# A change to a kernel

A Trainium2 kernel in raw Bass. Each change is traced through the code before it is run; then its result is given, and at the end why.

## The inputs

From the reference program:

~~~python
kernel_name = 'mk_macaron_d1_jaxref_r2_a18db4'
~~~

The reference program's inputs, by name, type and shape:

~~~text
L0_attn_x: float32 [8, 1024, 512]
L0_attn_Wq: float32 [256, 512]
L0_attn_Wk: float32 [256, 512]
L0_attn_Wv: float32 [512, 512]
L0_attn_Wog: float32 [512, 512]
L0_attn_Wi: float32 [8, 512]
L0_attn_bi: float32 [8]
L0_attn_Wf: float32 [8, 512]
L0_attn_bf: float32 [8]
L0_attn_ln_w: float32 [512]
L0_attn_ln_b: float32 [512]
L0_attn_Wout: float32 [512, 512]
L0_ffn_U1: float32 [512, 128]
L0_ffn_V1: float32 [128, 2048]
L0_ffn_b1: float32 [2048]
L0_ffn_U2: float32 [2048, 128]
L0_ffn_V2: float32 [128, 512]
L0_ffn_b2: float32 [512]
~~~

## The kernel

This version passes the check below. Parts that the changes do not touch are left out, as marked.

~~~python
from contextlib import ExitStack
import concourse.bass as bass
from concourse import mybir
P = 128
F32 = mybir.dt.float32
F32R = mybir.dt.float32r
ALU = mybir.AluOpType
ACT = mybir.ActivationFunctionType
LN_EPS = 1e-5
CELL_EPS = 1e-6
CAP = 15.0
class At:
    def __init__(self, pair, offset):
        self.pair, self.offset = pair, offset
    def __add__(self, k):
        return At(self.pair, self.offset + k)
    @property
    def parity(self):
        return self.offset % 2
    def count(self, per_step, more=0):
        return self.pair * (2 * per_step) + (self.offset * per_step + more)
    def turn(self):
        return self.pair + self.offset // 2
def as_f32(ap):
    return ap.bitcast(F32)
class Handover:
# ... lines 27 to 31 left out
    def load(self, sp, view):
        for i in range(2):
            sp.dma_start(self.x[:, 2 * i:2 * i + 2], view[:, 2 * i:2 * i + 2]).then_inc(self.loaded[i], 16)
# ... lines 35 to 47 left out
class Staging:
# ... lines 49 to 59 left out
    def behind(self, k, column=None):
        column = self.sources[k].shape[1] - 1 if column is None else column
# ... lines 62 to 70 left out
    def high(self, act, i):
        k, cols = self.parts[i]
        act.wait_ge(self.loaded[i % self.SLOTS], 16 * (i // self.SLOTS + 1))
        self.nc.scalar.activation(self.place[k][0][:, cols], self.slot(i), ACT.Copy, scale=0.5 if k in self.halved else 1.0)\
            .then_inc(self.rounded, 1)
        if i + self.AHEAD < len(self.parts):
            self.load(act, i + self.AHEAD)
    def low(self, dve, i):
        k, cols = self.parts[i]
        dve.wait_ge(self.rounded, i + 1)
        self.nc.vector.scalar_tensor_tensor(self.place[k][1][:, cols], self.slot(i), 0.5 if k in self.halved else 1.0,
                                            as_f32(self.place[k][0][:, cols]), ALU.mult, ALU.subtract).then_inc(self.split, 1)
def ffn_phase(nc, name, x_in, x_out, weights, staging, this, following, next_view, beside, stored, stored_before, at_act_end):
    T, D = x_in.shape
    TOK = 512
    TILES = TOK // P
    KD = D // P
    FT = staging.sources[f"{name} V1"].shape[1] // P
    NB = T // TOK
    RING = 4
    LAG = 3
    NORM_AT = 5
    TURN_AT = (10, 12, 13, 15)
# ... lines 94 to 99 stand in the diff
    with ExitStack() as ctx:
        def sb(label, shape, dt=F32):
            return ctx.enter_context(nc.sbuf_tensor(f"{name}_{label}", shape, dt))
        def sem(label):
            return ctx.enter_context(nc.semaphore(f"{name}_{label}"))
        x_slot = (this.x, sb("x_odd", [P, TILES, D]))
        xb = sb("xb", [P, 2, TILES, D])
        xn = sb("xn", [P, TILES, D])
        xt_hi = sb("xt_hi", [P, KD, TOK], F32R)
        xt_lo = sb("xt_lo", [P, KD, TOK], F32R)
        y_out = weights["out_buffer"]
        p_hi, p_lo = sb("p_hi", [P, TOK], F32R), sb("p_lo", [P, TOK], F32R)
        q_hi, q_lo = sb("q_hi", [P, TOK], F32R), sb("q_lo", [P, TOK], F32R)
        h_hi, h_lo = sb("h_hi", [P, RING, TOK], F32R), sb("h_lo", [P, RING, TOK], F32R)
        stats = sb("stats", [P, TILES, 6])
        mv = sb("mv", [P, TILES, 2])
        veps = sb("veps", [P, TILES])
        rstd = sb("rstd", [P, TILES])
        to_bank = [ctx.enter_context(nc.psum_tensor(f"{name}_to{i}", [P, 512], F32)) for i in range(2)]
        p_bank = ctx.enter_context(nc.psum_tensor(f"{name}_pb", [P, TOK], F32))
        q_bank = ctx.enter_context(nc.psum_tensor(f"{name}_qb", [P, TOK], F32))
        h_bank = [ctx.enter_context(nc.psum_tensor(f"{name}_hb{i}", [P, TOK], F32)) for i in range(RING)]
        loaded = [sem("loaded0"), sem("loaded1")]
        stats_raw, stats_done, veps_done, rstd_done = sem("stats_raw"), sem("stats_done"), sem("veps_done"), sem("rstd_done")
        xn_done, xb_done = sem("xn_done"), sem("xb_done")
        turned, xt_hi_done, xt_lo_done = sem("turned"), sem("xt_hi_done"), sem("xt_lo_done")
        p_done, p_hi_done, p_lo_done = sem("p_done"), sem("p_hi_done"), sem("p_lo_done")
        h_done, gelu_done, h_hi_done, h_lo_done = sem("h_done"), sem("gelu_done"), sem("h_hi_done"), sem("h_lo_done")
        h_used, q_hi_done, q_lo_done = sem("h_used"), sem("q_hi_done"), sem("q_lo_done")
        o_done, y_done = sem("o_done"), sem("y_done")
        (u1_hi, u1_lo), (v1_hi, v1_lo), (u2_hi, u2_lo), (v2_hi, v2_lo) = (staging.place[f"{name} {k}"] for k in ("U1", "V1", "U2", "V2"))
        split_here = beside is not None
        FIRST_PARTS = 3
        OWN_AT = [(0, 0), (0, 2), (0, 3), (0, 5), (0, 7), (0, 9), (0, 11)]
        BESIDE_AT = [(1, 0), (1, 3), (1, 12), (NB - 2, 0), (NB - 2, 3), (NB - 2, 9), (NB - 2, 12),
                     (NB - 1, 1), (NB - 1, 3), (NB - 1, 6), (NB - 1, 8), (NB - 1, 10), (NB - 1, 12)]
# ... lines 136 to 138 left out
        def steps(eng, front, step):
            front(At(0, 0))
            step(At(0, 0), 0, True, True, True)
            step(At(0, 1), 1, False, True, True)
            with eng.Fori(0, NB // 2 - 2) as pair:
                for u in (2, 3):
                    step(At(pair, u), None, False, True, True)
            step(At(0, NB - 2), NB - 2, False, True, False)
            step(At(0, NB - 1), NB - 1, False, False, False)
        @block.sync
        def _(sp):
            def part(n, view):
                i = n.pair * 2 + n.offset
                return view[bass.ds(i, 1)].rearrange("a p j d -> (a p) j d")
            def load(n):
                sp.dma_start(x_slot[n.parity][:, :, :], part(n, src)).then_inc(loaded[n.parity], 16)
            def load_behind(n):
                sp.wait_ge(xn_done, n.count(TILES, TILES))
                sp.wait_ge(xb_done, n.count(TILES, TILES))
                load(n + 2)
            def store(n):
                sp.wait_ge(y_done, n.count(TILES, TILES))
                sp.dma_start(part(n, dst), y_out[:, :, :]).then_inc(stored, 16)
            load(At(0, 1))
            if stored_before is not None:
                sp.wait_ge(*stored_before)
            load_behind(At(0, 0))
            if split_here:
                for to, source in weights["late_rows"]:
                    sp.dma_start(to, source).then_inc(weights["late_loaded"], 16)
            load_behind(At(0, 1))
            with sp.Fori(0, NB // 2 - 2) as pair:
                for u in range(2):
                    store(At(pair, u))
                    load_behind(At(pair, u + 2))
            if following is not None:
                sp.wait_ge(xn_done, (NB - 1) * TILES)
# ... lines 176 to 185 stand in the diff
                pool.wait_ge(stats_done, (n + -1).count(TILES, TILES))
                nc.gpsimd.tensor_tensor(veps[:, :], mv[:, :, 1], weights["ln_eps"][:, 0:TILES], ALU.add).then_inc(veps_done, 1)
                pool.wait_ge(veps_done, (n + -1).count(1, 1))
                nc.gpsimd.tensor_tensor(rstd[:, :], veps[:, :], minus_half[:, 0:TILES], ALU.pow).then_inc(rstd_done, 1)
                if not first:
                    pool.wait_ge(y_done, (n + -1).count(TILES))
                with_bias(n)
            def with_bias(n):
# ... lines 194 to 199 stand in the diff
                for u in (2, 3):
                    front(At(pair, u))
            if following is not None:
                following.deviation(nc, pool)
        @block.scalar
        def _(act):
            def turn(n, k):
                act.wait_ge(turned, n.count(KD, k + 1))
                nc.scalar.activation(xt_hi[:, k], to_bank[k % 2][:, :], ACT.Copy).then_inc(xt_hi_done, 1)
            def p_evac(n):
                act.wait_ge(p_done, n.count(1, 1))
                nc.scalar.activation(p_hi[:, :], p_bank[:, :], ACT.Copy).then_inc(p_hi_done, 1)
            def front(n):
                if split_here:
                    staging.high(act, 0)
                for t in range(KD):
                    turn(n, t)
                if split_here:
                    staging.high(act, 1)
                p_evac(n)
                if split_here:
                    staging.high(act, 2)
            def step(n, number, first, ahead, stats_ahead):
                for j in range(FT):
                    bank = h_bank[j % RING]
                    act.wait_ge(h_done, n.count(FT, j + 1))
# ... lines 226 to 229 left out
                    nc.scalar.activation(h_hi[:, j % RING], bank[:, :], ACT.Copy).then_inc(h_hi_done, 1)
                    if ahead and j - 1 in TURN_AT:
                        turn(n + 1, TURN_AT.index(j - 1))
                    if split_here and (number, j) in OWN_AT:
                        staging.high(act, FIRST_PARTS + OWN_AT.index((number, j)))
                    if split_here and (number, j) in BESIDE_AT:
                        staging.high(act, beside_from + BESIDE_AT.index((number, j)))
                if ahead:
                    turn(n + 1, KD - 1)
                    p_evac(n + 1)
                act.wait_ge(h_used, n.count(FT, FT))
                nc.scalar.activation(q_hi[:, :], q_bank[:, :], ACT.Copy).then_inc(q_hi_done, 1)
            steps(act, front, step)
            at_act_end()
        @block.vector
        def _(dve):
            def tile_stats(n, j):
                if j == 0:
                    dve.wait_ge(loaded[n.parity], (n.turn() + n.parity) * 16)
                nc.vector.bn_stats(stats[:, j], x_slot[n.parity][:, j]).then_inc(stats_raw, 1)
            def tile_moments(j):
                nc.vector.bn_aggr(mv[:, j], stats[:, j]).then_inc(stats_done, 1)
            def tile_norm(n, j):
# ... lines 253 to 255 left out
                nc.vector.tensor_scalar(xn[:, j], x_slot[n.parity][:, j], mv[:, j, 0:1], rstd[:, j:j + 1],
                                        ALU.subtract, ALU.mult).then_inc(xn_done, 1)
            def turn(n, k):
                dve.wait_ge(xt_hi_done, n.count(KD, k + 1))
                nc.vector.tensor_tensor(xt_lo[:, k], to_bank[k % 2][:, :], as_f32(xt_hi[:, k]), ALU.subtract)\
                    .then_inc(xt_lo_done, 1)
            def p_evac(n):
                dve.wait_ge(p_hi_done, n.count(1, 1))
                nc.vector.tensor_tensor(p_lo[:, :], p_bank[:, :], as_f32(p_hi[:, :]), ALU.subtract).then_inc(p_lo_done, 1)
            def residual(n, j):
                if j == 0:
                    dve.wait_ge(xb_done, n.count(TILES, TILES))
                    dve.wait_ge(stored, n.count(16))
                dve.wait_ge(o_done, n.count(TILES, j + 1))
                nc.vector.tensor_tensor(y_out[:, j], to_bank[j % 2][:, :], xb[:, n.parity, j], ALU.add)\
                    .then_inc(y_done, 1)
            def front(n):
                for j in range(TILES):
                    nc.vector.tensor_scalar(xn[:, j], this.x[:, j], this.mv[:, j, 0:1], this.rstd[:, j:j + 1],
                                            ALU.subtract, ALU.mult).then_inc(xn_done, 1)
                if split_here:
                    staging.low(dve, 0)
# ... lines 278 to 281 left out
                if split_here:
                    staging.low(dve, 1)
                next_statistics(n, 1)
                p_evac(n)
                if split_here:
                    staging.low(dve, 2)
# ... lines 288 to 293 left out
            def step(n, number, first, ahead, stats_ahead):
                for j in range(FT):
                    moments_of = STATS_AT.index(j - 1) if stats_ahead and j - 1 in STATS_AT else None
                    if moments_of is not None:
                        dve.wait_ge(stats_raw, (n + 1).count(TILES, moments_of + 1))
                    dve.wait_ge(h_hi_done, n.count(FT, j + 1))
                    nc.vector.tensor_tensor(h_lo[:, j % RING], h_bank[j % RING][:, :], as_f32(h_hi[:, j % RING]), ALU.subtract)\
                        .then_inc(h_lo_done, 1)
                    if moments_of is not None:
# ... lines 303 to 305 left out
                    if ahead and 0 <= j - NORM_AT < TILES:
# ... lines 307 to 310 left out
                        residual(n + -1, O_AT.index(j))
                    if split_here and (number, j) in OWN_AT:
                        staging.low(dve, FIRST_PARTS + OWN_AT.index((number, j)))
                    if split_here and (number, j) in BESIDE_AT:
                        staging.low(dve, beside_from + BESIDE_AT.index((number, j)))
                    if not ahead and following is not None and j == 7:
                        following.statistics(nc, dve)
                if ahead:
# ... lines 319 to 325 stand in the diff
            steps(dve, front, step)
        @block.tensor
        def _(pe):
            def product(out, w_hi, w_lo, m_hi, m_lo, start, stop):
                nc.tensor.matmul(out, w_hi, m_hi, start=start, stop=False)
                nc.tensor.matmul(out, w_lo, m_hi, start=False, stop=False)
                return nc.tensor.matmul(out, w_hi, m_lo, start=False, stop=stop)
            def turn(n, k, first=False):
                if k == 0:
                    pe.wait_ge(xn_done, n.count(TILES, TILES))
                    if not first:
                        pe.wait_ge(y_done, (n + -1).count(TILES))
                if k >= 2:
                    pe.wait_ge(xt_lo_done, n.count(KD, k - 1))
                for j in range(TILES):
                    last = nc.tensor.transpose(to_bank[k % 2][:, j * P:(j + 1) * P], xn[:, j, k * P:(k + 1) * P], ident[:, :])
                last.then_inc(turned, 1)
            def p_product(n):
                pe.wait_ge(p_lo_done, n.count(1))
                for k in range(KD):
                    pe.wait_ge(xt_lo_done, n.count(KD, k + 1))
                    last = product(p_bank[:, :], u1_hi[:, k * P:(k + 1) * P], u1_lo[:, k * P:(k + 1) * P],
                                   xt_hi[:, k], xt_lo[:, k], k == 0, k == KD - 1)
                last.then_inc(p_done, 1)
            def h_product(n, j):
# ... lines 351 to 354 left out
                f = slice(j * P, (j + 1) * P)
                product(h_bank[j % RING][:, :], v1_hi[:, f], v1_lo[:, f], p_hi[:, :], p_lo[:, :], True, True)\
                    .then_inc(h_done, 1)
            def q_product(n, j):
                if j == 0:
                    pe.wait_ge(q_lo_done, n.count(1))
                pe.wait_ge(h_lo_done, n.count(FT, j + 1))
                r = slice(j * P, (j + 1) * P)
                last = product(q_bank[:, :], u2_hi[:, r], u2_lo[:, r], h_hi[:, j % RING], h_lo[:, j % RING],
                               j == 0, j == FT - 1)
                last.then_inc(h_used, 1)
# ... lines 366 to 371 stand in the diff
                    pe.wait_ge(y_done, n.count(TILES, j - 1))
                t = slice(j * P, (j + 1) * P)
                product(to_bank[j % 2][:, :], q_hi[:, t], q_lo[:, t], v2_hi[:, :], v2_lo[:, :], True, True)\
                    .then_inc(o_done, 1)
            def front(n):
                for k in range(KD):
# ... lines 378 to 381 left out
            def step(n, number, first, ahead, stats_ahead):
# ... lines 383 to 399 left out
                if not ahead:
                    for j in range(TILES):
                        o_product(n, j, False)
            steps(pe, front, step)
def mlstm_phase(nc, x_in, x_out, seq, weights, staging, this, following, next_view, stored, stored_before, at_act_end):
    T, D = x_in.shape
    H = 8
    DK, DV = 32, D // H
    DV1 = DV + 1
    C = P
    TOK = 2 * C
    KD = D // P
    G = 2
    HG = H // G
    NS = T // TOK
    GATES = 40
    ROWS = 72
# ... lines 417 to 420 left out
    dst = x_out.rearrange("(n c p) d -> n p c d", p=P, c=2)
    with ExitStack() as ctx:
        def sb(label, shape, dt=F32):
            return ctx.enter_context(nc.sbuf_tensor(f"cell_{label}", shape, dt))
        def sem(label):
            return ctx.enter_context(nc.semaphore(f"cell_{label}"))
        def psum(label, shape):
            return ctx.enter_context(nc.psum_tensor(f"cell_{label}", shape, F32))
# ... lines 429 to 436 left out
        x_res, y_out = weights["out_buffer"][:, 0:2], weights["out_buffer"][:, 2:4]
# ... lines 438 to 443 left out
        q_d = sb("q_d", [P, 2, G, TOK])
        k_t = sb("k_t", [P, G, TOK])
        k_w = sb("k_w", [P, 2, 2, H * DK])
        v1 = sb("v1", [P, 2, 2, H, DV1])
# ... lines 448 to 458 left out
        state_bd = sb("state_bd", [P, G, HG, DV1])
# ... lines 460 to 468 left out
        n_b = psum("n_b", [P, G, 512])
# ... lines 470 to 478 left out
        S = {k: sem(k) for k in names.split()}
# ... lines 480 to 484 left out
        NEXT_PARTS = range(staging.first_of("ffn2 U1"), staging.behind("ffn2 V2"))
# ... lines 486 to 498 left out
        def _(sp):
            def part(n, view):
                return view[bass.ds(n.pair * 2 + n.offset, 1)].rearrange("a p c d -> (a p) c d")
            def load_ln(n):
                sp.dma_start(x_ln[:, n.parity], part(n, src)).then_inc(ln_loaded[n.parity], 16)
            def load_res(n):
                sp.dma_start(x_res[:, :, :], part(n, src)).then_inc(S["res_loaded"], 16)
            def write_parts(n, split, parts, scratch, written):
                sp.wait_ge(S[split], n.count(1, 1))
                sp.dma_start(scratch.rearrange("i p t -> p i t"), as_f32(parts[:, :, :, :]).rearrange("p i g t -> p i (g t)"))\
                    .then_inc(S[written], 16)
            def read_stack(n, order, stack, scratch, written, stacked):
                sp.wait_ge(S[written], n.count(16, 16))
                for i, part in enumerate(order):
                    sp.dma_start(as_f32(stack[i * DK:(i + 1) * DK]).rearrange("p j g t -> p j (g t)"),
                                 scratch[part].rearrange("(j p) t -> p j t", p=DK)).then_inc(S[stacked], 16)
# ... lines 515 to 520 left out
            def spread_d(n):
                sp.wait_ge(S["chain"], n.count(CHAIN, D_SUMMED))
                sp.dma_start(d_scratch, d_sum[:, :]).then_inc(S["d_written"], 16)
                sp.wait_ge(S["d_written"], n.count(16, 16))
                for j in range(HG):
                    sp.dma_start(e_d[j * DK:(j + 1) * DK, n.parity],
                                 d_scratch.rearrange("(g j) t -> j g t", j=HG)[j].partition_broadcast(DK)).then_inc(S["e_d_loaded"], 16)
                sp.dma_start(d_wide[:, :, :].rearrange("p h t -> p (h t)"), d_scratch.rearrange("h t -> (h t)").partition_broadcast(P))\
                    .then_inc(S["d_wide_loaded"], 16)
            def step(n, res, ln):
                if res:
                    write_both(n + 1)
                    spread_d(n + 1)
                    sp.wait_ge(S["s_done"], n.count(4, 4))
                    read_both(n + 1)
                if ln:
                    sp.wait_ge(S["turned"], (n + 1).count(2, 2))
                    load_ln(n + 3)
                sp.wait_ge(S["y_done"], n.count(2, 2))
                sp.dma_start(part(n, dst), y_out[:, :, :]).then_inc(stored, 16)
                if res:
                    load_res(n + 1)
            sp.wait_ge(*stored_before)
            load_res(At(0, 0))
            sp.wait_ge(S["turned"], 2)
            load_ln(At(0, 2))
            spread_d(At(0, 0))
            write_both(At(0, 0))
            read_both(At(0, 0))
            with sp.Fori(0, NS // 2 - 2) as pair:
                for u in range(2):
                    step(At(pair, u), True, True)
            for n in range(NS - 4, NS):
                if n == NS - 2:
                    sp.wait_ge(S["turned"], 2 * NS)
                    sp.wait_ge(stored, 16 * (NS - 2))
                    following.load(sp, next_view)
# ... lines 558 to 563 stand in the diff
            nc.gpsimd.memset(rows[:, :], 0.0).then_inc(S["made"], 1)
            nc.gpsimd.memset(zeros[:, :], 0.0).then_inc(S["made"], 1)
            nc.gpsimd.memset(m_run[:, :], 0.0).then_inc(S["made"], 1)
            nc.gpsimd.memset(keep_m[:, :], 0.0).then_inc(S["made"], 1)
            nc.gpsimd.memset(keep_c[:, :], 0.0).then_inc(S["made"], 1)
            def x_rstd(n):
                pool.wait_ge(S["stats_done"], (n + -2).count(2, 2))
# ... lines 571 to 579 left out
            def spread(n, c):
                if c == 0:
                    pool.wait_ge(S["n_done"], n.count(2, c + 1))
                else:
                    pool.wait_ge(S["ho_done"], n.count(2, 2))
                if c == 1 and n.parity == 1:
                    pool.wait_ge(S["keep_c_done"], n.turn() + 1)
                for g in range(G):
                    pool.wait_ge(S["c_done"], n.count(4, 2 * c + g + 1))
                    nc.gpsimd.tensor_tensor(state_bd[:, g], state[:, g].unsqueeze(1).broadcast_to([P, HG, DV1]),
                                            head_mask[:, :].unsqueeze(2).broadcast_to([P, HG, DV1]), ALU.mult)\
                        .then_inc(S["bd_done"], 1)
# ... lines 592 to 614 left out
        def _(act):
            def turn(n, first=False):
                if not first:
                    act.wait_ge(S["og_mm"], n.count(2))
                for b in range(2):
                    act.wait_ge(S["turned"], n.count(2, b + 1))
                    nc.scalar.activation(xt_hi[:, 2 * b:2 * b + 2], xt_bank[b][:, :], ACT.Copy).then_inc(S["xt_hi_done"], 1)
# ... lines 622 to 627 left out
            def q_evac(n):
                act.wait_ge(S["q_mm"], n.count(1, 1))
                nc.scalar.activation(q_s[:, :], wb[0][:, :], ACT.Copy, scale=QK_SCALE).then_inc(S["q_done"], 1)
            def q_round(n):
                act.wait_ge(S["q_done"], n.count(1, 1))
                act.wait_ge(S["q_written"], n.count(16))
                nc.scalar.activation(q_parts[:, 0], q_s[:, :, :], ACT.Copy).then_inc(S["q_hi_done"], 1)
            def k_evac(n):
                act.wait_ge(S["k_mm"], n.count(1, 1))
                act.wait_ge(S["k_written"], n.count(16))
                nc.scalar.activation(k_parts[:, 0], wb[1][:, :], ACT.Copy).then_inc(S["k_hi_done"], 1)
                nc.scalar.activation(k_t[:, :, :], wb[1][:, :], ACT.Copy).then_inc(S["k_done"], 1)
# ... lines 640 to 647 left out
            def og_finish(n, c):
                act.wait_ge(S["og_tanh_done"], n.count(2, c + 1))
                nc.scalar.activation(og[:, :], og[:, :], ACT.Copy, scale=0.5, bias=0.5).then_inc(S["og_done"], 1)
            def e_cols(n):
                act.wait_ge(S["cols_done"], n.count(1, 1))
                nc.scalar.activation(e_last[:, :, :], cols[:, n.parity, :, 64:72], ACT.Exp).then_inc(S["e_cols_done"], 1)
                nc.scalar.activation(e_m[:, n.parity], cols[:, n.parity, :, 32:40], ACT.Exp, scale=-1.0).then_inc(S["e_cols_done"], 1)
            def e_d_evac(n):
                act.wait_ge(S["e_d_loaded"], n.count(16 * HG, 16 * HG))
                nc.scalar.activation(e_d[:, n.parity], e_d[:, n.parity], ACT.Exp).then_inc(S["e_d_done"], 1)
            def decay_weights(n, c, g):
                act.wait_ge(S["e_done"], n.count(2, g + 1))
                act.wait_ge(S["cols_done"], n.count(1, 1))
                for j in range(HG):
                    r = g * HG + j
                    last = nc.scalar.activation(wt[:, g, j, c], wt[:, g, j, c], ACT.Exp, bias=cols[:, n.parity, c, r:r + 1])
                last.then_inc(S["wt_done"], 1)
            def new_evac(n):
                act.wait_ge(S["new_done"], n.count(1, 1))
                act.wait_ge(S["c_done"], n.count(4))
                nc.scalar.activation(new_part[:, :, :, :], new_bank, ACT.Copy).then_inc(S["new_copied"], 1)
            def hot_evac(n, c):
                act.wait_ge(S["hot_mm"], n.count(2, c + 1))
                nc.scalar.activation(hot_hi[:, :, :], wb[c][:, :], ACT.Copy).then_inc(S["hot_hi_done"], 1)
            def front(n):
# ... lines 673 to 683 left out
                v_evac(n, 1)
                turn(n + 1)
                og_evac(n, 1)
                og_finish(n, 1)
                e_d_evac(n)
                new_evac(n)
                gate_tanh(n + 1)
# ... lines 691 to 712 stand in the diff
                if ahead:
                    v_evac(n + 1, 0)
                    og_evac(n + 1, 0)
                    e_cols(n + 1)
                    og_finish(n + 1, 0)
                    v_evac(n + 1, 1)
                    e_d_evac(n + 1)
                hot_evac(n, 0)
# ... lines 721 to 727 stand in the diff
                if ahead:
                    og_evac(n + 1, 1)
                    og_finish(n + 1, 1)
                hot_evac(n, 1)
                if ln_ahead:
                    gate_tanh(n + 2)
            steps(act, front, step)
            at_act_end()
        @block.vector
        def _(dve):
            def x_stats(n):
                dve.wait_ge(ln_loaded[n.parity], n.turn() * 16)
                for j in range(2):
                    nc.vector.bn_stats(stats[:, j], x_ln[:, n.parity, j]).then_inc(S["stats_raw"], 1)
# ... lines 742 to 745 left out
            def x_norm(n):
                dve.wait_ge(S["rstd_done"], (n + -2).count(1, 1))
                for j in range(2):
                    nc.vector.tensor_scalar(x_ln[:, n.parity, j], x_ln[:, n.parity, j], mv[:, j, 0:1], rstd[:, j:j + 1],
                                            ALU.subtract, ALU.mult).then_inc(S["xn_done"], 1)
            def turn(n):
                for b in range(2):
                    dve.wait_ge(S["xt_hi_done"], n.count(2, b + 1))
                    ks = slice(2 * b, 2 * b + 2)
                    nc.vector.tensor_tensor(xt_lo[:, ks], xt_bank[b][:, :], as_f32(xt_hi[:, ks]), ALU.subtract)\
                        .then_inc(S["xt_lo_done"], 1)
            def gate_chain(n):
# ... lines 758 to 762 left out
                f, i, m, m_prev = gate[:, 0], gate[:, 1], m_run[:, 1:TOK + 1], m_run[:, 0:TOK]
# ... lines 764 to 781 left out
                for c in range(2):
                    t = slice(c * C, (c + 1) * C)
                    last = (c + 1) * C - 1
# ... lines 785 to 791 left out
            def q_low(n):
                dve.wait_ge(S["q_hi_done"], n.count(1, 1))
                nc.vector.tensor_tensor(q_parts[:, 1], q_s[:, :, :], as_f32(q_parts[:, 0]), ALU.subtract).then_inc(S["q_lo_done"], 1)
# ... lines 795 to 806 left out
            def q_decayed(n):
                dve.wait_ge(S["e_d_done"], n.count(1, 1))
                dve.wait_ge(S["q_done"], n.count(1, 1))
                nc.vector.tensor_tensor(q_d[:, n.parity], q_s[:, :], e_d[:, n.parity], ALU.mult).then_inc(S["q_d_done"], 1)
            def exponents(n, g):
                dve.wait_ge(S["d_wide_loaded"], n.count(16, 16))
                nc.vector.tensor_tensor(wt[:, g].rearrange("p j c t -> p (j c) t"),
                                        d_wide[:, g * HG:(g + 1) * HG].rearrange("p j (c t) -> p (j c) t", c=2),
                                        mask[:, :].unsqueeze(1).broadcast_to([P, 2 * HG, C]), ALU.add).then_inc(S["e_done"], 1)
            def attend(n, c, g):
                dve.wait_ge(S["wt_done"], n.count(4, 2 * c + g + 1))
                dve.wait_ge(S["s_done"], n.count(4, 2 * c + g + 1))
                nc.vector.tensor_tensor(a[:, g].rearrange("p (j t) -> p j t", j=HG), s_b[:, :].rearrange("p (j t) -> p j t", j=HG),
                                        wt[:, g, :, c], ALU.mult).then_inc(S["a_done"], 1)
            def normalise(n, c):
                dve.wait_ge(S["n_done"], n.count(2, c + 1))
                dve.wait_ge(S["e_cols_done"], n.count(2, 2))
                num = n_b[:, :, 0:HG * DV1].rearrange("p g (h e) -> p g h e", e=DV1)
                qn = num[:, :, :, DV]
                nc.vector.scalar_tensor_tensor(den[:, :, :], qn, -1.0, e_m[:, n.parity, c].rearrange("p (g h) -> p g h", g=G),
                                               ALU.mult, ALU.max).then_inc(S["den_step"], 1)
                dve.wait_ge(S["den_step"], n.count(8, 4 * c + 1))
                nc.vector.tensor_tensor(den[:, :, :], qn, den[:, :, :], ALU.max).then_inc(S["den_step"], 1)
                dve.wait_ge(S["den_step"], n.count(8, 4 * c + 2))
                nc.vector.tensor_scalar(den[:, :, :], den[:, :, :], CELL_EPS, None, ALU.add).then_inc(S["den_step"], 1)
                dve.wait_ge(S["den_step"], n.count(8, 4 * c + 3))
                nc.vector.reciprocal(rden[:, :, :], den[:, :, :]).then_inc(S["den_step"], 1)
                dve.wait_ge(S["den_step"], n.count(8, 4 * c + 4))
                nc.vector.tensor_tensor(h[:, :].rearrange("p (g h e) -> p g h e", g=G, e=DV), num[:, :, :, 0:DV],
                                        rden[:, :, :].unsqueeze(3).broadcast_to([P, G, HG, DV]), ALU.mult)\
                    .then_inc(S["h_done"], 1)
            def update_state(n, c):
                if c == 0:
                    dve.wait_ge(S["new_copied"], n.count(1, 1))
                    dve.wait_ge(S["bd_done"], n.count(4))
                else:
                    dve.wait_ge(S["bd_done"], n.count(4, 2))
                for g in range(G):
                    last = (c + 1) * C - 1
# ... lines 846 to 853 left out
            def h_statistics(n, c):
                dve.wait_ge(S["h_done"], n.count(2, c + 1))
# ... lines 856 to 859 left out
            def gated(n, c):
                dve.wait_ge(S["h_stats_done"], n.count(2, c + 1))
                dve.wait_ge(S["ogw_done"], n.count(4, 2 * c + 2))
                nc.vector.scalar_tensor_tensor(h[:, :], h[:, :], h_mv[:, 0:1], ogw[:, c], ALU.subtract, ALU.mult)\
# ... lines 864 to 868 left out
            def hot_evac(n, c):
                dve.wait_ge(S["hot_hi_done"], n.count(2, c + 1))
                nc.vector.tensor_tensor(hot_lo[:, :, :], wb[c][:, :], as_f32(hot_hi[:, :, :]), ALU.subtract)\
                    .then_inc(S["hot_lo_done"], 1)
            def residual(n, c):
                if c == 0:
                    dve.wait_ge(S["res_loaded"], n.count(16, 16))
                    dve.wait_ge(stored, n.count(16))
                dve.wait_ge(S["y_mm"], n.count(2, c + 1))
                nc.vector.tensor_tensor(y_out[:, c], wb[c][:, :], x_res[:, c], ALU.add).then_inc(S["y_done"], 1)
            def first_norm(n):
                for j in range(2):
                    r = 2 * n.offset + j
                    nc.vector.tensor_scalar(x_ln[:, n.parity, j], x_ln[:, n.parity, j], this.mv[:, r, 0:1], this.rstd[:, r:r + 1],
                                            ALU.subtract, ALU.mult).then_inc(S["xn_done"], 1)
            def front(n):
# ... lines 885 to 887 left out
                dve.wait_ge(S["made"], MADE)
                gate_chain(n)
                q_low(n)
                k_low(n)
                cols_evac(n)
                k_weighted(n)
# ... lines 894 to 911 stand in the diff
                    following.statistics(nc, dve)
                if ahead:
                    q_low(n + 1)
                attend(n, 0, 1)
                if ln_ahead:
                    x_moments(n + 2)
# ... lines 918 to 930 stand in the diff
                if ahead:
                    k_weighted(n + 1)
# ... lines 933 to 938 stand in the diff
                if not n.offset:
# ... lines 940 to 946 stand in the diff
                h_statistics(n, 1)
# ... lines 948 to 956 stand in the diff
                hot_evac(n, 1)
                if ahead:
                    q_decayed(n + 1)
# ... lines 960 to 965 stand in the diff
        def _(pe):
            def product(out, pairs):
                for i, (w_hi, w_lo, m_hi, m_lo) in enumerate(pairs):
                    nc.tensor.matmul(out, w_hi, m_hi, start=(i == 0), stop=False)
                    nc.tensor.matmul(out, w_lo, m_hi, start=False, stop=False)
                    last = nc.tensor.matmul(out, w_hi, m_lo, start=False, stop=(i == len(pairs) - 1))
                return last
            def turn(n):
                pe.wait_ge(S["xn_done"], n.count(2, 2))
                for b in range(2):
                    for k in (2 * b, 2 * b + 1):
                        for j in range(2):
                            last = nc.tensor.transpose(xt_bank[b][:, (k % 2) * TOK + j * P:(k % 2) * TOK + (j + 1) * P],
                                                       x_ln[:, n.parity, j, k * P:(k + 1) * P], ident[:, :])
                    last.then_inc(S["turned"], 1)
# ... lines 981 to 985 left out
            def gate_pass(n, i):
                k, part = i // 3, i % 3
                s = slice(k * GATES, (k + 1) * GATES)
                last = nc.tensor.matmul(gb[0:GATES, 0:TOK], w["gate"][1 if part == 1 else 0][:, s],
                                        xt_lo[:, k] if part == 2 else xt_hi[:, k], start=(i == 0), stop=(i == GATE_PASSES - 1))
                if i == GATE_PASSES - 1:
                    last.then_inc(S["gates_done"], 1)
# ... lines 993 to 996 left out
            def qk_part(bank, n, base):
                for g in range(G):
                    at = [slice(k * 2 * G * P + base + g * P, k * 2 * G * P + base + (g + 1) * P) for k in range(KD)]
                    last = product(bank[:, g * TOK:(g + 1) * TOK],
                                   [(w["qk"][0][:, s], w["qk"][1][:, s], xt_hi[:, k], xt_lo[:, k]) for k, s in enumerate(at)])
# ... lines 1002 to 1004 left out
            def k_proj(n):
                qk_part(wb[1], n, G * P).then_inc(S["k_mm"], 1)
# ... lines 1007 to 1015 left out
            def turn_rows(n):
                pe.wait_ge(S["chain"], n.count(CHAIN, CHAIN))
                for c in range(2):
                    last = nc.tensor.transpose(gb[:, 256 + c * ROWS:256 + (c + 1) * ROWS], rows[0:ROWS, c * C:(c + 1) * C],
                                               ident[0:ROWS, 0:ROWS])
                last.then_inc(S["rows_turned"], 1)
            def turn_k(n):
                pe.wait_ge(S["k_done"], n.count(1, 1))
                pe.wait_ge(S["v_done"], n.count(2, 1))
                for c in range(2):
                    for g in range(G):
                        last = nc.tensor.transpose(wb[0][:, c * 256 + g * P:c * 256 + (g + 1) * P],
                                                   k_t[:, g, c * C:(c + 1) * C], ident[:, :])
                last.then_inc(S["kt_mm"], 1)
            def scores_ready(n, c, g):
                pe.wait_ge(S["a_done"], n.count(4, 2 * c + g))
                pe.wait_ge(S["k_stacked"], n.count(48, 48))
                pe.wait_ge(S["q_stacked"], n.count(48, 48))
            def score(n, c, g, j):
                s = slice(c * C, (c + 1) * C)
                last = nc.tensor.matmul(s_b[:, j * C:(j + 1) * C], k_stack[:, j, g, s], q_stack[:, j, g, s], start=True, stop=True)
                if j == HG - 1:
                    last.then_inc(S["s_done"], 1)
            def scores(n, c, g):
                scores_ready(n, c, g)
                for j in range(HG):
                    score(n, c, g, j)
            def first_scores(n):
                pe.wait_ge(S["og_tanh_done"], n.count(2, 2))
                scores(n, 0, 0)
            def gates_and_first_scores(after, n):
                gates_ready(after)
                for i in range(GATE_PASSES):
                    gate_pass(after, i)
                    if i == GATE_PASSES - HG - 1:
                        pe.wait_ge(S["og_tanh_done"], n.count(2, 2))
# ... lines 1052 to 1069 stand in the diff
                for c in range(2):
                    for g in range(G):
                        for j in range(HG):
                            r = g * HG + j
                            last = nc.tensor.matmul(new_bank[j * DK:(j + 1) * DK, c, g],
                                                    k_w[:, n.parity, c, r * DK:(r + 1) * DK], v1[:, n.parity, c, r],
                                                    start=True, stop=True)
                last.then_inc(S["new_done"], 1)
            def turn_h(n, c):
                pe.wait_ge(S["ho_done"], n.count(2, c + 1))
                for k in range(KD):
                    last = nc.tensor.transpose(wb[c][:, k * P:(k + 1) * P], ho[:, k * P:(k + 1) * P], ident[:, :])
                last.then_inc(S["hot_mm"], 1)
# ... lines 1083 to 1104 left out
            def step(n, ahead, ln_ahead):
                f = n + 1
                if ahead:
                    pe.wait_ge(S["xt_lo_done"], f.count(2, 2))
                    if n.offset:
                        pe.wait_ge(S["y_done"], n.count(2, -1))
                    q_proj(f)
                if ahead:
                    pe.wait_ge(S["y_done"], n.count(2))
                    k_proj(f)
                scores(n, 0, 1)
# ... lines 1116 to 1123 stand in the diff
                    og_proj(f, 0)
                    turn_rows(f)
                scores(n, 1, 1)
                if ln_ahead:
                    turn(n + 2)
                if ahead:
                    pe.wait_ge(S["og_tanh_done"], f.count(2, 1))
                    v_proj(f, 1)
                numerator(n, 1)
                if ahead:
                    state_products(f)
                else:
                    pe.wait_ge(S["y_done"], n.count(2, -1))
# ... lines 1137 to 1142 left out
                if not ahead:
                    pe.wait_ge(S["y_done"], n.count(2))
                turn_h(n, 1)
                if ln_ahead:
# ... lines 1147 to 1151 left out
def macaron_kernel(nc, x, wqk, wvo, wgate, wout, gate_bias, ln_w, ln_b, u1, v1, b1, u2, v2, b2,
# ... lines 1153 to 1158 left out
    with ExitStack() as ctx:
        def sb(label, shape, dt=F32):
            return ctx.enter_context(nc.sbuf_tensor(label, shape, dt))
        def sem(label):
            return ctx.enter_context(nc.semaphore(label))
# ... lines 1164 to 1171 left out
        staging = Staging(nc, sb("staging", [P, Staging.SLOTS, WIDTH]), sources, order, ("ffn1 V2", "ffn2 V2"), sem)
# ... lines 1173 to 1227 left out
        stored = [sem(f"stored{i}") for i in range(3)]
        NB, NS = Bs * seq // 512, Bs * seq // 256
        cell_view = x1[0:4 * P].rearrange("(n p) d -> p n d", p=P)
        with ExitStack() as first:
            for k, d in ffn_parts.items():
                staging.place[f"ffn1 {k}"] = tuple(first.enter_context(nc.sbuf_tensor(f"{k}_{part}", [P, d.shape[1]], F32R))
# ... lines 1234 to 1239 left out
def kernel(**inputs):
# ... lines 1241 to 1246 left out
    NH, PARTS, F_ROW, I_ROW, GATES = 8, 128, 0, 32, 40
# ... lines 1248 to 1287 left out
~~~

## The check

Each version is built for the chip and then run in the instruction-level simulator with its race detector on. The run must end, and the outputs must be finite and agree with the reference within bounds. A version can fail by a data race, a semaphore race, a deadlock, NaN or inf, wrong values, a read of memory that it has not written, or a refusal by the build. The simulator fills memory that was never written with NaN and refuses most reads of bytes that still belong to an earlier tile.

## Change 1, to the kernel above

~~~diff
--- before.py
+++ after.py
@@ -94,6 +94,7 @@
     STATS_AT = (9, 10, 11, 13)
     P_BEFORE = 13
     O_AT = (2, 3, 5, 6)
+    ALL, HALVES = slice(0, TOK), (slice(0, TOK // 2), slice(TOK // 2, TOK))
     assert NB % 2 == 0 and NB >= 6 and FT == 16 and KD == 4 and TURN_AT[-1] == FT - 1
     src = x_in.rearrange("(n p j) d -> n p j d", p=P, j=TILES)
     dst = x_out.rearrange("(n p j) d -> n p j d", p=P, j=TILES)
@@ -176,10 +177,15 @@
                 sp.wait_ge(xb_done, (NB - 1) * TILES)
                 sp.wait_ge(stored, 16 * (NB - 4))
                 following.load(sp, next_view)
-            for n in range(NB - 4, NB):
+            for n in range(NB - 4, NB - 1):
                 store(At(0, n))
-            if following is None:
-                sp.wait_ge(stored, 16 * NB)
+            if following is not None:
+                store(At(0, NB - 1))
+            else:
+                for j in range(TILES):
+                    sp.wait_ge(y_done, (NB - 1) * TILES + j + 1)
+                    sp.dma_start(part(At(0, NB - 1), dst)[:, j:j + 1], y_out[:, j:j + 1]).then_inc(stored, 16)
+                sp.wait_ge(stored, 16 * (NB - 1 + TILES))
         @block.gpsimd
         def _(pool):
             def front(n, first=False):
@@ -194,6 +200,7 @@
                 for j in range(TILES):
                     nc.gpsimd.tensor_tensor(xb[:, n.parity, j], x_slot[n.parity][:, j], b2_half[:, :], ALU.add)\
                         .then_inc(xb_done, 1)
+            pool.wait_ge(xn_done, TILES)
             with_bias(At(0, 0))
             front(At(0, 1), first=True)
             with pool.Fori(0, NB // 2 - 1) as pair:
@@ -319,7 +326,8 @@
                     turn(n + 1, KD - 1)
                     p_evac(n + 1)
                 dve.wait_ge(q_hi_done, n.count(1, 1))
-                nc.vector.tensor_tensor(q_lo[:, :], q_bank[:, :], as_f32(q_hi[:, :]), ALU.subtract).then_inc(q_lo_done, 1)
+                for t in (ALL,) if ahead else HALVES:
+                    nc.vector.tensor_tensor(q_lo[:, t], q_bank[:, t], as_f32(q_hi[:, t]), ALU.subtract).then_inc(q_lo_done, 1)
                 if not ahead:
                     for j in range(TILES):
                         residual(n, j)
@@ -366,6 +374,8 @@
             def o_product(n, j, behind_turn):
                 if j == 0:
                     pe.wait_ge(q_lo_done, n.count(1, 1))
+                if j == 2 and not behind_turn:
+                    pe.wait_ge(q_lo_done, n.count(1, 2))
                 if j < 2 and behind_turn:
                     pe.wait_ge(xt_lo_done, (n + 1).count(KD, KD - 1 + j))
                 else:
@@ -558,6 +568,7 @@
                 step(At(0, n), n + 1 < NS, n + 3 < NS)
         @block.gpsimd
         def _(pool):
+            pool.wait_ge(S["xn_done"], 2)
             nc.gpsimd.memset(state[:, :, :], 0.0).then_inc(S["made"], 1)
             nc.gpsimd.memset(state_bd[:, :, :, :], 0.0).then_inc(S["made"], 1)
             nc.gpsimd.memset(v1[:, :, :, :, :], 1.0).then_inc(S["made"], 1)
@@ -691,22 +702,18 @@
                 for i in OUT_PARTS[0:2]:
                     staging.high(act, i)
             def step(n, ahead, ln_ahead):
-                if not ahead:
-                    staging.high(act, NEXT_PARTS[0])
                 decay_weights(n, 0, 0)
                 if ahead:
                     q_evac(n + 1)
                     q_round(n + 1)
-                if not ahead:
-                    staging.high(act, NEXT_PARTS[1])
                 decay_weights(n, 0, 1)
-                if not ahead:
-                    for i in NEXT_PARTS[2:8]:
-                        staging.high(act, i)
                 if ahead:
                     k_evac(n + 1)
                 for g in range(G):
                     decay_weights(n, 1, g)
+                if not ahead:
+                    for i in NEXT_PARTS[0:6]:
+                        staging.high(act, i)
                 if not n.offset:
                     for i in OUT_PARTS[2:]:
                         staging.high(act, i)
@@ -721,7 +728,7 @@
                 if ahead:
                     new_evac(n + 1)
                 else:
-                    for i in NEXT_PARTS[8:]:
+                    for i in NEXT_PARTS[6:]:
                         staging.high(act, i)
                 if ln_ahead:
                     turn(n + 2)
@@ -894,18 +901,14 @@
                 turn(n + 1)
                 q_decayed(n)
             def step(n, ahead, ln_ahead):
-                exponents(n, 0)
+                if ahead:
+                    exponents(n, 0)
                 if not n.offset:
                     for i in OUT_PARTS[0:2]:
                         staging.low(dve, i)
-                if not ahead:
-                    staging.low(dve, NEXT_PARTS[0])
-                    attend(n, 0, 0)
-                exponents(n, 1)
-                if ahead:
-                    attend(n, 0, 0)
-                else:
-                    staging.low(dve, NEXT_PARTS[1])
+                if ahead:
+                    exponents(n, 1)
+                attend(n, 0, 0)
                 if ln_ahead:
                     x_stats(n + 2)
                 elif ahead:
@@ -918,13 +921,13 @@
                 if ahead:
                     k_low(n + 1)
                     gate_chain(n + 1)
-                else:
-                    for i in NEXT_PARTS[2:5]:
+                attend(n, 1, 0)
+                if not ahead:
+                    for i in NEXT_PARTS[0:2]:
                         staging.low(dve, i)
-                attend(n, 1, 0)
-                normalise(n, 0)
                 if ln_ahead:
                     x_norm(n + 2)
+                normalise(n, 0)
                 if ahead:
                     cols_evac(n + 1)
                 update_state(n, 0)
@@ -933,6 +936,8 @@
                 h_statistics(n, 0)
                 attend(n, 1, 1)
                 h_moments()
+                if not ahead:
+                    staging.low(dve, NEXT_PARTS[2])
                 gated(n, 0)
                 update_state(n, 1)
                 keep_state(n)
@@ -940,7 +945,7 @@
                     for i in OUT_PARTS[2:]:
                         staging.low(dve, i)
                 if not ahead:
-                    for i in NEXT_PARTS[5:8]:
+                    for i in NEXT_PARTS[3:6]:
                         staging.low(dve, i)
                     hot_evac(n, 0)
                 normalise(n, 1)
@@ -948,9 +953,12 @@
                 if ahead:
                     hot_evac(n, 0)
                 else:
-                    staging.low(dve, NEXT_PARTS[8])
+                    staging.low(dve, NEXT_PARTS[6])
                 h_moments()
                 gated(n, 1)
+                if not ahead:
+                    for i in NEXT_PARTS[7:9]:
+                        staging.low(dve, i)
                 if ln_ahead:
                     turn(n + 2)
                 residual(n, 0)
@@ -960,6 +968,9 @@
                 else:
                     for i in NEXT_PARTS[9:]:
                         staging.low(dve, i)
+                if ahead and not ln_ahead:
+                    for g in range(G):
+                        exponents(n + 1, g)
                 residual(n, 1)
             steps(dve, front, step)
         @block.tensor
@@ -1052,18 +1063,22 @@
                         scores_ready(n, 0, 0)
                     if GATE_PASSES - HG <= i + 1 < GATE_PASSES:
                         score(n, 0, 0, i + 1 - (GATE_PASSES - HG))
+            def numerator_part(n, c, g):
+                if g == 0:
+                    pe.wait_ge(S["h_done"], n.count(2, c))
+                    pe.wait_ge(S["q_d_done"], n.count(1, 1))
+                pe.wait_ge(S["bd_done"], n.count(4, 2 * c))
+                nc.tensor.matmul(n_b[:, g, 0:HG * DV1], q_d[:, n.parity, g, c * C:(c + 1) * C],
+                                 state_bd[:, g].rearrange("p h e -> p (h e)"), start=True, stop=False)
+                pe.wait_ge(S["a_done"], n.count(4, 2 * c + g + 1))
+                for j in range(HG):
+                    last = nc.tensor.matmul(n_b[:, g, j * DV1:(j + 1) * DV1], a[:, g, j * C:(j + 1) * C],
+                                            v1[:, n.parity, c, g * HG + j], start=False, stop=(j == HG - 1))
+                if g == G - 1:
+                    last.then_inc(S["n_done"], 1)
             def numerator(n, c):
-                pe.wait_ge(S["h_done"], n.count(2, c))
-                pe.wait_ge(S["q_d_done"], n.count(1, 1))
                 for g in range(G):
-                    pe.wait_ge(S["bd_done"], n.count(4, 2 * c))
-                    nc.tensor.matmul(n_b[:, g, 0:HG * DV1], q_d[:, n.parity, g, c * C:(c + 1) * C],
-                                     state_bd[:, g].rearrange("p h e -> p (h e)"), start=True, stop=False)
-                    pe.wait_ge(S["a_done"], n.count(4, 2 * c + g + 1))
-                    for j in range(HG):
-                        last = nc.tensor.matmul(n_b[:, g, j * DV1:(j + 1) * DV1], a[:, g, j * C:(j + 1) * C],
-                                                v1[:, n.parity, c, g * HG + j], start=False, stop=(j == HG - 1))
-                last.then_inc(S["n_done"], 1)
+                    numerator_part(n, c, g)
             def state_products(n):
                 pe.wait_ge(S["k_w_done"], n.count(2, 2))
                 pe.wait_ge(S["v_done"], n.count(2, 2))
@@ -1116,8 +1131,13 @@
                 if ahead:
                     pe.wait_ge(S["q_done"], f.count(1, 1))
                     v_proj(f, 0)
-                numerator(n, 0)
-                scores(n, 1, 0)
+                if ahead:
+                    numerator(n, 0)
+                    scores(n, 1, 0)
+                else:
+                    numerator_part(n, 0, 0)
+                    scores(n, 1, 0)
+                    numerator_part(n, 0, 1)
                 if ahead:
                     turn_k(f)
                     pe.wait_ge(S["k_lo_done"], f.count(1, 1))
~~~

### Trace

1. The hunks in order.
 - `ALL`/`HALVES` are new constants.
 - The last ffn phase stores its last block tile by tile (`y_done`, `stored`, `y_out`).
 - The ffn Pool waits `xn_done` for TILES before `with_bias(At(0, 0))`.
 - The last ffn step writes `q_lo` in two halves (two `q_lo_done`).
 - `o_product` gains a wait at j == 2.
 - The cell's Pool waits `S["xn_done"]` for 2 before its memsets.
 - Cell ACT moves `staging.high` of NEXT_PARTS: [0:6], then [6:].
 - Cell DVE moves the last step's `exponents` into step NS-2, regroups `staging.low`, and puts `x_norm` ahead of `normalise(n, 0)`.
 - PE splits `numerator` into `numerator_part`; in the last step `scores(n, 1, 0)` goes between the parts (`n_b`, `s_b`, `a`).

2. Tile stores. TILES = 4. Could the old wait `stored >= 16*n` be met by the wrong increments? The first tile DMA waits `y_done >= (NB-1)*4 + 1`, which follows `residual(NB-1, 0)`, which passed `dve.wait_ge(stored, n.count(16))` = 16*(NB-1). All NB-1 earlier stores are complete by then, so the four new DMAs add only beyond that value. The final wait is 16*(NB-1+4), the full total, so partial counts cannot satisfy it. The Trainium skill's DMA page warns that in-flight DMAs sharing a semaphore can fill one another's count; here only the total is awaited. Tile j is read from `y_out[:, j:j+1]` while DVE writes j+1, and the bytes are disjoint. The range to NB-1 plus the tail covers every block in both branches.

3. Halves of `q_lo`. In the last step n = NB-1, earlier steps gave NB-1 increments. The half increments make NB and NB+1. `o_product` j = 0 waits `n.count(1, 1)` = NB: columns 0:256 are written, and j = 0, 1 read 0:128 and 128:256. j = 2 waits `n.count(1, 2)` = NB+1, so 256:512 is written. Does PE meet DVE in one bank? PE writes `to_bank[0]` and `to_bank[1]` while DVE reads `q_bank`, a separate bank-sized tensor. The extra wait is skipped with `behind_turn`; the only printed call with False is under `if not ahead`. Other readers of `q_lo_done` (`q_product` j == 0, `n.count(1)`) precede it. The legality of `q_lo[:, t]` matches the full-width operand, with one PSUM input.

4. ffn Pool wait. Can it hang? `xn_done` reaches 4 from the first four instructions of the DVE `front`, which use `this.x`, `this.mv`, `this.rstd` and carry no printed wait on this Pool. `load_behind` only waits on both counts. It closes.

5. Cell Pool wait. The memsets give `made`, and DVE waits `made` for MADE in `front`. Does anything give `xn_done` 2 before that? `first_norm` increments it twice per call; the lines of `front` before `made` are left out. The printed lines after `made` start with `gate_chain(n)`, which needs gates of block 0 and so its transposes, which wait `xn_done` 2. `x_norm` serves only n+2, and no `first_norm` appears among the lines after, so block 0's must stand ahead of `made`. No cycle shows.

6. `exponents` moved. In step NS-2 (`ahead` and not `ln_ahead`) DVE writes `wt` for NS-1 after `attend(n, 1, 1)`, the last reader of the old `wt`; that attend had `wt_done` 4n+4, so all ACT in-place exps are finished. The wait is `d_wide_loaded` 16*NS. SP issues that in `spread_d(n + 1)` of its step NS-2, before its own `s_done` and `y_done` waits. Its `chain` count comes from `gate_chain(n + 1)`, earlier in the same DVE step. `q_decayed(n + 1)` just before already depends on `e_d_loaded` from the same `spread_d`, so no new dependence arises. The guard on `residual(n, 1)` is not upstream. `e_done` still counts g = 0 then 1, and the last step issues none. Each block gets exactly two.

7. `x_norm` ahead of `normalise(n, 0)`. It needs `rstd_done` from Pool's `x_rstd`, fed by `x_moments(n + 2)` earlier in the step. Could Pool sit in `spread(n, 0)` first? That needs `c_done` from `update_state(n, 0)`, which followed `x_norm` in the old order too; so `x_rstd` cannot stand behind it. Pool's step lines are left out; no printed line ties `x_rstd` to `h_done`.

8. PE last step. Order: `scores(0,1)`, part g = 0 (`a_done` 4n+1), `scores(1,0)` (`a_done` 4n+2), part g = 1, `scores(1,1)`. Does `attend(n, 1, 0)` overwrite `a[:, 0]` under PE? It waits `s_done` 4n+3, given by `scores(1,0)`, issued after part 0; the skill's tensor page says matmuls complete in program order. `a[:, 1]` is overwritten after `s_done` 4n+4, behind part 1. `s_b` is rewritten after `attend(0,1)` finished. `n_b` halves are 512 fp32 each, one bank per g, so `start=True` of g = 1 leaves g = 0's bits. `n_done` still rises once, at g = 1, and `normalise` waits for it. `h_done` and `q_d_done` are waited at g = 0, before both parts.

9. Staging order and deadlock. High: 0..5, 6... Low: 0,1 | 2 | 3..5 | 6 | 7,8 | 9... Both are contiguous, so `rounded` and `split` counts keep their meaning. `load` is left out; take the worst case, where `high(i)` waits for `low(i)`. ACT's highs 0..5 precede `hot_evac(n, 0)`; DVE's lows 0..5 precede its own `hot_evac(n, 0)`. Lows 0, 1 follow `attend(1, 0)`, needing only ACT decays, all issued before high 0. Between come `normalise(n, 0)`, `gated(n, 0)` and `update_state`, fed by PE, Pool and ACT's work of the earlier step (`e_cols`, `new_evac`, `og_finish`), none behind ACT's highs.

10. Afterwards highs 6.. follow ACT `hot_evac(n, 0)`, which needs `turn_h(n, 0)` after `gated(n, 0)`: done by then. Lows 6, 7, 8 precede DVE `hot_evac(n, 1)`, and lows 9.. follow it, exactly the earlier split at 9. So the requirement on slots for ACT's highs before `hot_evac(n, 1)` is unchanged. `gated(n, 1)` between low 6 and 7 uses `ogw` and statistics, not ACT's tail.

11. No fault was found. The riskiest accesses are the `a` overwrite, closed by `s_done` behind part 0 in PE order, and the early `wt` write, closed by DVE's wait for `n_done` in `normalise(n, 1)`, which PE gives only behind `a_done` 4n+4 of `attend(n, 1, 1)`. Residual doubt lies in left-out Pool and staging lines. The forecast is that the version passes.

Verdict before the run: it passes the check (chance of passing: 88 in 100).

### Result

The version passed the check. It also gave the right result on a Trainium2 chip.

## Why change 1 passed

A near version failed with a data race:

~~~text
PsumBankConflict: PSUM bank conflict (core 0): DVE READ(ffn1_qb) and the earlier Activation READ(ffn1_qb) both use PSUM bank 3, partitions 0-31, and nothing orders them: the earlier instruction is Activation instruction #659 and engine DVE is only synchronized with Activation instructions through #658.
Prior Instruction I-963 : ACT Activation out=[dt.float32r@ffn1_q_hi_set+256:[[512, 128], [1, 256]]] in=[dt.float32@ffn1_qb_set+256:[[512, 128], [1, 256]], 0, 1, 0] func=ActivationFunctionType.Copy  update:S[ffn1_q_hi_done]++1
[cut]
~~~

From that version to this one:

~~~diff
--- before.py
+++ after.py
@@ -246,6 +246,5 @@
                     p_evac(n + 1)
                 act.wait_ge(h_used, n.count(FT, FT))
-                for t in (ALL,) if ahead else HALVES:
-                    nc.scalar.activation(q_hi[:, t], q_bank[:, t], ACT.Copy).then_inc(q_hi_done, 1)
+                nc.scalar.activation(q_hi[:, :], q_bank[:, :], ACT.Copy).then_inc(q_hi_done, 1)
             steps(act, front, step)
             at_act_end()
@@ -327,6 +326,6 @@
                     turn(n + 1, KD - 1)
                     p_evac(n + 1)
-                for i, t in enumerate((ALL,) if ahead else HALVES):
-                    dve.wait_ge(q_hi_done, n.count(1, 1 + i))
+                dve.wait_ge(q_hi_done, n.count(1, 1))
+                for t in (ALL,) if ahead else HALVES:
                     nc.vector.tensor_tensor(q_lo[:, t], q_bank[:, t], as_f32(q_hi[:, t]), ALU.subtract).then_inc(q_lo_done, 1)
                 if not ahead:
~~~

The easiest place to break is the last block's split of `q_bank` into two halves. Only the subtraction is halved (`for t in (ALL,) if ahead else HALVES`). ACT still rounds the whole bank with one `nc.scalar.activation(q_hi[:, :], q_bank[:, :], ACT.Copy)`, and DVE waits `q_hi_done` for `n.count(1, 1)` = NB before either half. So ACT's only read of the bank is complete before DVE reads it.

The near version halved ACT's copy too and waited `n.count(1, 1 + i)`. Its message shows ACT's copy of columns from 256 (`ffn1_q_hi_set+256`) as Activation #659, with DVE synchronized only through #658, likely the first half's copy. The DVE reader is cut from the message; it is likely the first half's subtraction. Disjoint columns do not help: by the Trainium skill's PSUM page, two engines must not use one bank and quadrant at once, two reads included. The near version on a chip: not run.

The halved writes reach PE safely. The subtractions bring `q_lo_done` to NB, then NB+1. `o_product` j = 0 and 1 read columns 0:256 behind NB, and j = 2 waits `n.count(1, 2)` = NB+1 before reading 256 upward.

The trace in hindsight. Step 3 decided the halved `q_lo`: its counts NB and NB+1 recount correctly. It asked only whether PE meets DVE in one bank; the pair that the near version broke, ACT against DVE on `q_bank`, is never examined, and step 11 names other accesses as riskiest. Step 8's order of scores and numerator parts holds.

Step 9 is false in "needing only ACT decays": `attend` also waits `s_done`, 4n+3 for `attend(n, 1, 0)`. Its deadlock conclusion survives, since PE supplies that count.

Step 5 inferred from the printed lines that `first_norm` stands in left-out ones, step 7 lacked Pool's step, and steps 9 and 10 lacked `load`. The passing run settles those doubts for the simulator, and the correct chip run shows a right result there.

To carry over. When an evacuation of one PSUM bank is cut into column pieces across ACT and DVE on the same partitions, check that every access of one engine to that bank is ordered with every access of the other, in one direction or the other, not merely that the second engine waits for the columns it needs.
